# A change to a kernel

A Trainium2 kernel in Tile for eight cores. Each change is traced through the code before it is run; then its result is given, and at the end why.

## The inputs

From the reference program:

~~~python
kernel_name = 'mk_xattn_seq_d2_seqx_r4_f9a3ee'
~~~

The reference program's inputs, by name, type and shape, before any split over the cores:

~~~text
x: bfloat16 [128, 128, 256]
ctx_1024: bfloat16 [128, 128, 256]
mask_1x1xSxS2_fk1: bfloat16 [1, 1, 128, 128]
mask_Bx1x1xS2_fk0: bfloat16 [128, 1, 1, 128]
L0_xattn_mask: bfloat16 [256, 256]
L0_xattn_wq: bfloat16 [128, 16, 3]
L0_xattn_wk: bfloat16 [128, 16, 3]
L0_xattn_wv: bfloat16 [128, 16, 3]
L0_xattn_gamma: bfloat16 [128]
L0_xattn_beta: bfloat16 [128]
L1_xattn_mha1_wq: bfloat16 [256, 256]
L1_xattn_mha1_bq: bfloat16 [256]
L1_xattn_mha1_wk: bfloat16 [256, 256]
L1_xattn_mha1_bk: bfloat16 [256]
L1_xattn_mha1_wv: bfloat16 [256, 256]
L1_xattn_mha1_bv: bfloat16 [256]
L1_xattn_mha1_wo: bfloat16 [256, 256]
L1_xattn_mha1_bo: bfloat16 [256]
L1_xattn_mha2_wq: bfloat16 [256, 256]
L1_xattn_mha2_bq: bfloat16 [256]
L1_xattn_mha2_wk: bfloat16 [256, 256]
L1_xattn_mha2_bk: bfloat16 [256]
L1_xattn_mha2_wv: bfloat16 [256, 256]
L1_xattn_mha2_bv: bfloat16 [256]
L1_xattn_mha2_wo: bfloat16 [256, 256]
L1_xattn_mha2_bo: bfloat16 [256]
L1_xattn_ffn_w1: bfloat16 [256, 1024]
L1_xattn_ffn_b1: bfloat16 [1024]
L1_xattn_ffn_w2: bfloat16 [1024, 256]
L1_xattn_ffn_b2: bfloat16 [256]
L1_xattn_ln1_g: bfloat16 [256]
L1_xattn_ln1_b: bfloat16 [256]
L1_xattn_ln2_g: bfloat16 [256]
L1_xattn_ln2_b: bfloat16 [256]
L1_xattn_ln3_g: bfloat16 [256]
L1_xattn_ln3_b: bfloat16 [256]
~~~

## The kernel

This version passes the check below.

~~~python
from concourse import bass, mybir
from concourse.masks import make_identity
F32 = mybir.dt.float32
BF = mybir.dt.bfloat16
ACT = mybir.ActivationFunctionType
ALU = mybir.AluOpType
AX = mybir.AxisListType
NU = 8
LAG = 4
SHIFT2 = 30.0
SUM_LO, SUM_HI = 1e-30, 1e30
def input_shard_spec():
    ax = ("core_a", "core_b", "hbm")
    return {
        "x": (ax, None, None),
        "ctx_1024": (ax, None, None),
        "mask_Bx1x1xS2_fk0": (ax, None, None, None),
    }
class NS:
    pass
def bc(ap, n):
    return ap.unsqueeze(1).to_broadcast([128, n, ap.shape[1]])
def load_unit(tc, P, u, ins):
    nc = tc.nc
    ts = []
    for n, src in (("xp", "x"), ("cp", "ctx_1024")):
        t = P.io.tile([128, 2, 258], BF, name=n)
        nc.sync.dma_start(out=t[:, :, 1:257], in_=ins[src][bass.ds(2 * u, 2), :, :].rearrange("b c l -> c b l"))
        nc.gpsimd.tensor_copy(t[:, :, 0:258:257], t[:, :, 2:256:253])
        ts.append(t)
    return ts
def setup_a(tc, ins, P):
    nc = tc.nc
    W = NS()
    W.safe = False
    c = P.const
    m8 = c.tile([128, 8], F32, name="m8")
    nc.gpsimd.memset(m8[:], 1.0)
    nc.gpsimd.affine_select(out=m8[:], in_=m8[:], pattern=[[-16, 8]], compare_op=ALU.is_ge, fill=0.0, base=0, channel_multiplier=1)
    nc.gpsimd.affine_select(out=m8[:], in_=m8[:], pattern=[[16, 8]], compare_op=ALU.is_ge, fill=0.0, base=15, channel_multiplier=-1)
    W.ident = c.tile([128, 128], BF, name="ident")
    make_identity(nc, W.ident[:])
    wc = {}
    for n in ("wq", "wk", "wv"):
        wc[n] = c.tile([128, 16, 3], BF, name="w_c" + n)
        nc.scalar.dma_start(out=wc[n][:], in_=ins["L0_xattn_" + n][:, :, :])
    W.io0 = load_unit(tc, P, 0, ins)
    m0 = c.tile([128, 2, 256], BF, name="w_m0")
    nc.sync.dma_start(out=m0[:], in_=ins["L0_xattn_mask"][:, :].rearrange("(t p) k -> p t k", p=128))
    meo = c.tile([128, 2], F32, name="meo")
    W.me, W.mo = meo[:, 0:1], meo[:, 1:2]
    for n in ("wq", "wk", "wv"):
        wt = c.tile([128, 3, 128], BF, name="ct" + n)
        ps = P.ps.tile([128, 3, 128], BF, name="ps_w", tag="a")
        for t in range(3):
            ex = P.tmp.tile([128, 8, 16], BF, name="ex")
            nc.vector.tensor_tensor(out=ex[:], in0=bc(wc[n][:, :, t], 8), in1=m8[:].unsqueeze(2).to_broadcast([128, 8, 16]), op=ALU.mult)
            nc.tensor.transpose(ps[:, t, :], ex[:].rearrange("p g i -> p (g i)"), W.ident[:])
        nc.vector.tensor_copy(wt[:], ps[:])
        setattr(W, "c" + n, wt)
        if n == "wq":
            nc.vector.tensor_reduce(out=meo[:], in_=m8[:].rearrange("p (g e) -> p e g", e=2), axis=AX.X, op=ALU.add)
    e0 = c.tile([128, 2, 256], BF, name="e0")
    nc.scalar.activation(e0[:], m0[:], ACT.Exp, scale=-1e9)
    W.e0 = e0
    W.eps = {}
    for e in (1e-5, 1e-6):
        W.eps[e] = c.tile([128, 1], F32, name="eps%d" % len(W.eps))
        nc.vector.memset(W.eps[e][:], e)
    W.onec = c.tile([128, 1], BF, name="onec")
    nc.vector.memset(W.onec[:], 1.0)
    W.va0 = [c.tile([128, 4, 8, 17], BF, name="va0_%d" % i) for i in range(3)]
    W.va1 = [c.tile([128, 2, 16, 17], BF, name="va1_%d" % i) for i in range(3)]
    W.va2 = [c.tile([128, 2, 16, 17], BF, name="va2_%d" % i) for i in range(3)]
    for v in W.va0 + W.va1 + W.va2:
        nc.vector.memset(v[:, :, :, 16:17], 1.0)
    return W
def setup_b(tc, ins, P, W):
    nc = tc.nc
    c = P.const
    def load(name, shape, ap, eng):
        t = c.tile(shape, BF, name="w_" + name)
        eng.dma_start(out=t[:], in_=ap)
        return t
    W.g0 = load("g0", [128, 128], ins["L0_xattn_gamma"][:].unsqueeze(0).to_broadcast([128, 128]), nc.sync)
    W.b0 = load("b0", [128, 128], ins["L0_xattn_beta"][:].unsqueeze(0).to_broadcast([128, 128]), nc.sync)
    for n in ("wk", "wq", "wv", "wo"):
        setattr(W, "mha1" + n, load("mha1" + n, [128, 2, 256], ins["L1_xattn_mha1_" + n][:, :].rearrange("(t p) f -> p t f", p=128), nc.sync))
    rows = c.tile([28, 128], BF, name="vrows")
    names = ["mha1_bq", "mha1_bk", "mha1_bv", "mha2_bq", "mha2_bk", "mha2_bv", "ln1_g", "ln1_b", "ln2_g", "ln2_b"]
    r = 0
    W.col = {}
    for i, n in enumerate(names):
        nc.sync.dma_start(out=rows[r:r + 2, :], in_=ins["L1_xattn_" + n][:].rearrange("(t p) -> t p", p=128))
        W.col[n] = r
        r += 2
    nc.sync.dma_start(out=rows[r:r + 8, :], in_=ins["L1_xattn_ffn_b1"][:].rearrange("(t p) -> t p", p=128))
    W.col["ffn_b1"] = r
    mb = load("mb", [128, 128], ins["mask_1x1xSxS2_fk1"][0, 0, 0:1, :].to_broadcast([128, 128]), nc.sync)
    brow = c.tile([1, 3, 256], BF, name="brow")
    for i, n in enumerate(("mha1_bo", "mha2_bo", "ffn_b2")):
        nc.sync.dma_start(out=brow[:, i, :], in_=ins["L1_xattn_" + n][:].unsqueeze(0))
    m2 = load("m2", [16, 128], ins["mask_Bx1x1xS2_fk0"][:, 0, 0, :], nc.sync)
    for n in ("wk", "wq", "wv", "wo"):
        setattr(W, "mha2" + n, load("mha2" + n, [128, 2, 256], ins["L1_xattn_mha2_" + n][:, :].rearrange("(t p) f -> p t f", p=128), nc.sync))
    W.w1 = load("w1", [128, 2, 1024], ins["L1_xattn_ffn_w1"][:, :].rearrange("(t p) f -> p t f", p=128), nc.sync)
    W.w2 = load("w2", [128, 8, 256], ins["L1_xattn_ffn_w2"][:, :].rearrange("(t p) f -> p t f", p=128), nc.sync)
    W.g3 = load("g3", [128, 256], ins["L1_xattn_ln3_g"][:].unsqueeze(0).to_broadcast([128, 256]), nc.sync)
    W.b3 = load("b3", [128, 256], ins["L1_xattn_ln3_b"][:].unsqueeze(0).to_broadcast([128, 256]), nc.sync)
    ps = P.ps.tile([128, 28], BF, name="ps_v", tag="a")
    nc.tensor.transpose(ps[:], rows[:], W.ident[0:28, 0:28])
    W.cols = c.tile([128, 28], F32, name="cols")
    nc.vector.tensor_copy(W.cols[:], ps[:])
    colsb = c.tile([128, 28], BF, name="colsb")
    nc.vector.tensor_copy(colsb[:], W.cols[:])
    W.ones2 = c.tile([128, 128], BF, name="ones2")
    nc.vector.memset(W.ones2[:], 0.0)
    nc.vector.memset(W.ones2[0:1, :], 1.0)
    W.brows = c.tile([128, 3, 256], BF, name="brows")
    nc.vector.memset(W.brows[:], 0.0)
    for i, k in enumerate(("mha1", "mha2")):
        ps = P.ps.tile([1, 256], F32, name="ps_b", tag="a")
        cv = W.col[k + "_bv"]
        for t in range(2):
            nc.tensor.matmul(ps[:], colsb[:, cv + t:cv + t + 1], getattr(W, k + "wo")[:, t, :], start=(t == 0), stop=(t == 1))
        nc.vector.tensor_tensor(out=W.brows[0:1, i, :], in0=ps[:], in1=brow[:, i, :], op=ALU.add)
    nc.vector.tensor_copy(W.brows[0:1, 2, :], brow[:, 2, :])
    W.rg, W.rb = {}, {}
    for i, n in ((1, "ln1"), (2, "ln2")):
        W.rg[n] = load("rg" + n, [128, 256], ins["L1_xattn_%s_g" % n][:].unsqueeze(0).to_broadcast([128, 256]), nc.sync)
        t = load("rb" + n, [128, 256], ins["L1_xattn_%s_b" % n][:].unsqueeze(0).to_broadcast([128, 256]), nc.sync)
        ps = P.ps.tile([128, 256], F32, name="ps_r", tag="a")
        nc.tensor.matmul(ps[:], W.ones2[:], W.brows[:, i, :], start=True, stop=True)
        W.rb[n] = c.tile([128, 256], BF, name="rbb" + n)
        nc.vector.tensor_tensor(out=W.rb[n][:], in0=ps[:], in1=t[:], op=ALU.add)
    ps = P.ps.tile([128, 16], BF, name="ps_m2", tag="a")
    nc.tensor.transpose(ps[:], m2[:], W.ident[0:16, 0:16])
    W.m2c = c.tile([128, 16], F32, name="m2c")
    nc.vector.tensor_scalar(W.m2c[:], ps[:], -1e9, -SHIFT2, op0=ALU.mult, op1=ALU.add)
    W.mb = mb
    pieces = (-3992977408.0, -7012352.0, -10240.0)
    assert sum(pieces) == -4e9
    pid3 = c.tile([128, 4], F32, name="pid3")
    nc.gpsimd.iota(pid3[:], pattern=[[-32, 4]], base=0, channel_multiplier=1, allow_small_or_imprecise_dtypes=True)
    sel = c.tile([128, 3, 4], F32, name="sel")
    for i in range(3):
        nc.vector.tensor_scalar(sel[:, i, :], pid3[:], float(i), pieces[i], op0=ALU.is_equal, op1=ALU.mult)
    val = c.tile([128, 1], F32, name="val")
    nc.vector.tensor_reduce(out=val[:], in_=sel[:], axis=AX.XY, op=ALU.add)
    W.crow = c.tile([128, 512], BF, name="crow")
    nc.vector.memset(W.crow[:], 1.0)
    nc.vector.tensor_scalar(W.crow[:], W.crow[:], val[:], None, op0=ALU.mult)
    mm = c.tile([128, 1], F32, name="mm")
    nc.vector.tensor_reduce(out=mm[:], in_=mb[:], axis=AX.X, op=ALU.min)
    W.mmb = c.tile([128, 1], F32, name="mmb")
    nc.vector.tensor_scalar(W.mmb[:], mm[:], 1e9, None, op0=ALU.mult)
def rstd_of(nc, P, W, mv, n, eps):
    ln = P.st.tile([128, 4], F32, name="ln")
    nc.scalar.activation(ln[:, 0:n], mv[:, 0:n, 1], ACT.Ln, bias=W.eps[eps][:])
    rs = P.st.tile([128, 4], F32, name="rs")
    nc.scalar.activation(rs[:, 0:n], ln[:, 0:n], ACT.Exp, scale=-0.5)
    return rs
def masked_pair(nc, P, W, qf, shape, tag):
    qe = P.w.tile(shape, BF, name="qe" + tag)
    qo = P.w.tile(shape, BF, name="qo" + tag)
    nc.vector.tensor_scalar(qe[:], qf[:], W.me, None, op0=ALU.mult)
    nc.gpsimd.tensor_scalar(qo[:], qf[:], W.mo, 1.0, op0=ALU.mult, op1=ALU.mult)
    return qe, qo
def rc_of(P, W, u, o):
    if W.safe:
        return P.st.tile([128, 16], F32, name="src")[:]
    return P.rc[:, 96 * u + o:96 * u + o + 16]
def causal(nc, p, n):
    nc.gpsimd.affine_select(out=p, in_=p, pattern=[[0, n], [1, 128]], compare_op=ALU.is_ge, fill=0.0, base=0, channel_multiplier=-1)
def layer0(tc, P, W, u, ins):
    nc = tc.nc
    xp, cp = W.io0 if u is P.u0 else load_unit(tc, P, u, ins)
    psq = P.ps.tile([128, 2, 256], F32, name="psq", tag="a")
    for t in range(3):
        nc.tensor.matmul(psq[:], W.cwq[:, t, :], xp[:, :, t:t + 256], start=(t == 0), stop=(t == 2))
    qf = P.w.tile([128, 2, 256], BF, name="qf0")
    nc.scalar.copy(qf[:], psq[:])
    qe, qo = masked_pair(nc, P, W, qf, [128, 2, 256], "0")
    yield
    psk = P.ps.tile([128, 2, 256], F32, name="psk", tag="a")
    for t in range(3):
        nc.tensor.matmul(psk[:], W.cwk[:, t, :], cp[:, :, t:t + 256], start=(t == 0), stop=(t == 2))
    kf = P.w.tile([128, 2, 256], BF, name="kf0")
    nc.vector.tensor_copy(kf[:], psk[:])
    yield
    psv = P.ps.tile([128, 4, 128], F32, name="psv", tag="a")
    for b in range(2):
        for kt in range(2):
            for t in range(3):
                nc.tensor.matmul(psv[:, b * 2 + kt, :], cp[:, b, kt * 128 + t:kt * 128 + t + 128], W.cwv[:, t, :], start=(t == 0), stop=(t == 2))
    va = W.va0[0 if W.safe else u % 3]
    nc.scalar.copy(va[:, :, :, 0:16], psv[:].rearrange("p k (h d) -> p k h d", d=16))
    yield
    pt0, pt1 = {}, {}
    sc = float(8.0 ** -0.5)
    def scores0(b):
        ss = [P.ps2.tile([128, 2, 512], F32, name="s2", tag="s") for _ in range(2)]
        for e, q in ((0, qe), (1, qo)):
            for g in range(4):
                r = 32 * g
                nc.tensor.matmul(ss[g // 2][:, g % 2, e * 256:(e + 1) * 256], kf[r:r + 32, b, 0:128], q[r:r + 32, b, :], start=True, stop=True)
        for half in range(2):
            p = P.pt.tile([128, 4, 256], BF, name="pt0")
            nc.scalar.activation(p[:].rearrange("p (g e) q -> p g (e q)", g=2), ss[half][:], ACT.Exp, scale=sc)
            causal(nc, p[:, :, 0:128], 4)
            pt0[b, half] = p
    def scores1():
        ss = [P.ps2.tile([128, 2, 512], F32, name="s2", tag="s") for _ in range(2)]
        for b in range(2):
            for e, q in ((0, qe), (1, qo)):
                for g in range(4):
                    r = 32 * g
                    o = (b * 2 + e) * 128
                    nc.tensor.matmul(ss[g // 2][:, g % 2, o:o + 128], kf[r:r + 32, b, 128:256], q[r:r + 32, b, 128:256], start=True, stop=True)
        for half in range(2):
            p = P.pt.tile([128, 8, 128], BF, name="pt1")
            nc.scalar.activation(p[:].rearrange("p (g e) q -> p g (e q)", g=2), ss[half][:], ACT.Exp, scale=sc)
            causal(nc, p[:], 8)
            pt1[half] = p
    if not W.safe:
        scores1()
        yield
        yield
        scores0(0)
        yield
        yield
        scores0(1)
        yield
        yield
    psc = P.ps.tile([128, 4, 128], BF, name="psc", tag="a")
    for b in range(2):
        for t in range(2):
            nc.tensor.transpose(psc[:, b * 2 + t, :], cp[:, b, 1 + t * 128:129 + t * 128], W.ident[:])
    cT = P.l.tile([128, 4, 128], BF, name="cT")
    nc.vector.tensor_copy(cT[:], psc[:])
    yield
    xr = P.w.tile([128, 4, 128], F32, name="xr")
    mv = P.st.tile([128, 4, 2], F32, name="mv")
    bs = P.st.tile([128, 4, 6], F32, name="bs")
    for b in range(2):
        po = P.ps.tile([128, 16, 17], F32, name="po", tag="a")
        for qt in range(2):
            for h in range(8):
                if W.safe:
                    r, q = 32 * (h // 2), (qe, qo)[h % 2]
                    pT = safe_head(nc, P, W, q[r:r + 32, b, qt * 128:(qt + 1) * 128], kf[r:r + 32, b, :], W.M0[:, qt, :], sc)
                    for kt in range(2):
                        nc.tensor.matmul(po[:, qt * 8 + h, :], pT[:, kt, :], va[:, b * 2 + kt, h, :], start=(kt == 0), stop=(kt == 1))
                    continue
                half, ge = h // 4, h % 4
                o, m = qt * 8 + h, min(3, 8 - h)
                nc.tensor.matmul(po[:, o:o + m, :], pt0[b, half][:, ge, qt * 128:(qt + 1) * 128], va[:, b * 2, h:h + m, :], start=True, stop=(qt == 0))
                if qt == 1:
                    nc.tensor.matmul(po[:, o:o + m, :], pt1[half][:, (ge // 2) * 4 + b * 2 + ge % 2, :], va[:, b * 2 + 1, h:h + m, :], start=False, stop=True)
        psx = P.ps.tile([128, 2, 128], BF, name="psx", tag="a")
        for qt in range(2):
            nc.tensor.transpose(psx[:, qt, :], xp[:, b, 1 + qt * 128:129 + qt * 128], W.ident[:])
        rc = rc_of(P, W, u, 16 * b)
        nc.vector.reciprocal(rc, po[:, :, 16])
        on = P.w.tile([128, 16, 16], F32, name="on0")
        nc.vector.tensor_tensor(out=on[:], in0=po[:, :, 0:16], in1=rc.unsqueeze(2).to_broadcast([128, 16, 16]), op=ALU.mult)
        nc.vector.tensor_tensor(out=xr[:, 2 * b:2 * b + 2, :], in0=psx[:], in1=on[:].rearrange("p (t h) d -> p t (h d)", t=2), op=ALU.add)
        yield
        for qt in range(2):
            nc.vector.bn_stats(out=bs[:, 2 * b + qt, :], in_=xr[:, 2 * b + qt, :])
        for qt in range(2):
            nc.vector.bn_aggr(out=mv[:, 2 * b + qt, :], in_=bs[:, 2 * b + qt, :])
    yield
    rs = rstd_of(nc, P, W, mv, 4, 1e-5)
    yield
    z = P.w.tile([128, 4, 128], BF, name="z0")
    for i in range(4):
        nc.vector.tensor_scalar(z[:, i, :], xr[:, i, :], mv[:, i, 0:1], rs[:, i:i + 1], op0=ALU.subtract, op1=ALU.mult)
    x1 = P.l.tile([128, 4, 128], BF, name="x1")
    nc.vector.tensor_tensor(out=x1[:], in0=z[:], in1=bc(W.g0[:], 4), op=ALU.mult)
    nc.vector.tensor_tensor(out=x1[:], in0=x1[:], in1=bc(W.b0[:], 4), op=ALU.add)
    return x1, cT
def mha(tc, P, W, u, k, xq, xkv, res=None):
    nc = tc.nc
    first = k == "mha1"
    wq, wk, wv, wo = (getattr(W, k + n) for n in ("wq", "wk", "wv", "wo"))
    xq4 = xq[:].rearrange("p (b t) c -> p b t c", b=2)
    xk4 = xkv[:].rearrange("p (b t) c -> p b t c", b=2)
    def proj(w, x4, bias, name):
        ps = P.ps.tile([128, 2, 2, 128], F32, name="psp", tag="a")
        for t in range(2):
            for dt in range(2):
                nc.tensor.matmul(ps[:, t, :, :], w[:, dt, t * 128:(t + 1) * 128], x4[:, :, dt, :], start=(dt == 0), stop=(dt == 1))
        o = P.w.tile([128, 2, 2, 128], BF, name=name)
        cb = W.col[k + bias]
        nc.vector.tensor_tensor(out=o[:].rearrange("p t b c -> p t (b c)"), in0=ps[:].rearrange("p t b c -> p t (b c)"),
                                in1=W.cols[:, cb:cb + 2].unsqueeze(2).to_broadcast([128, 2, 256]), op=ALU.add)
        return o
    qf = proj(wq, xq4, "_bq", "qf" + k)
    yield
    kf = proj(wk, xk4, "_bk", "kf" + k)
    qe, qo = masked_pair(nc, P, W, qf, [128, 2, 2, 128], k)
    yield
    psv = P.ps.tile([128, 2, 256], F32, name="psv1", tag="a")
    for b in range(2):
        for dt in range(2):
            nc.tensor.matmul(psv[:, b, :], xk4[:, b, dt, :], wv[:, dt, :], start=(dt == 0), stop=(dt == 1))
    if first:
        va = W.va1[0 if W.safe else u % 3]
        nc.scalar.copy(va[:, :, :, 0:16], psv[:].rearrange("p b (h d) -> p b h d", d=16))
    else:
        va = W.va2[0 if W.safe else u % 3]
        nc.scalar.copy(va[:, :, :, 0:16], psv[:].rearrange("p b (h d) -> p b h d", d=16))
    yield
    ats = []
    for b in range(2):
        pts = []
        if not W.safe:
            ss = [P.ps2.tile([128, 2, 512], F32, name="s2", tag="s") for _ in range(2)]
            if first:
                for g in range(4):
                    r = 32 * g
                    nc.tensor.matmul(ss[g // 2][:, g % 2, :], W.mb[r:r + 32, :], W.crow[r:r + 32, :], start=True, stop=False)
            for t in range(2):
                for e, q in ((0, qe), (1, qo)):
                    for g in range(4):
                        r = 32 * g
                        o = (t * 2 + e) * 128
                        nc.tensor.matmul(ss[g // 2][:, g % 2, o:o + 128], kf[r:r + 32, t, b, :], q[r:r + 32, t, b, :], start=not first, stop=(not first or (t == 1 and e == 1)))
            bias = W.mmb[:] if first else W.m2c[:, 2 * u + b:2 * u + b + 1]
            for half in range(2):
                p = P.pt.tile([128, 2, 4, 128], BF, name="ptm")
                nc.scalar.activation(p[:].rearrange("p g e q -> p g (e q)"), ss[half][:], ACT.Exp, scale=0.25, bias=bias)
                pts.append(p)
            yield
            yield
        po = P.ps.tile([128, 16, 17], F32, name="po1", tag="a")
        for h in range(16):
            t, g, e = h // 8, (h % 8) // 2, h % 2
            if W.safe:
                r, q = 32 * g, (qe, qo)[e]
                pT = safe_head(nc, P, W, q[r:r + 32, t, b, :], kf[r:r + 32, t, b, :], (W.M1 if first else W.M2[b])[:], 0.25)
                nc.tensor.matmul(po[:, h, :], pT[:, 0, :], va[:, b, h, :], start=True, stop=True)
                continue
            m = min(3, 16 - h)
            nc.tensor.matmul(po[:, h:h + m, :], pts[g // 2][:, g % 2, t * 2 + e, :], va[:, b, h:h + m, :], start=True, stop=True)
        rc = rc_of(P, W, u, (32 if first else 64) + 16 * b)
        nc.vector.reciprocal(rc, po[:, :, 16])
        at = P.w.tile([128, 16, 16], BF, name="at" + k)
        nc.vector.tensor_tensor(out=at[:], in0=po[:, :, 0:16], in1=rc.unsqueeze(2).to_broadcast([128, 16, 16]), op=ALU.mult)
        ats.append(at)
    yield
    psT = P.ps.tile([128, 4, 128], BF, name="psT", tag="a")
    for b in range(2):
        for t in range(2):
            nc.tensor.transpose(psT[:, b * 2 + t, :], ats[b][:, 8 * t:8 * t + 8, :].rearrange("p h d -> p (h d)"), W.ident[:])
    aT = P.w.tile([128, 4, 128], BF, name="aT" + k)
    nc.vector.tensor_copy(aT[:], psT[:])
    yield
    psy = P.ps.tile([128, 2, 256], F32, name="psy", tag="a")
    for b in range(2):
        if first:
            nc.tensor.matmul(psy[:, b, :], W.ones2[:], W.brows[:, 0, :], start=True, stop=False)
            for t in range(2):
                nc.tensor.matmul(psy[:, b, t * 128:(t + 1) * 128], xq[:, b * 2 + t, :], W.ident[:], start=False, stop=False)
        for t in range(2):
            nc.tensor.matmul(psy[:, b, :], aT[:, b * 2 + t, :], wo[:, t, :], start=(not first and t == 0), stop=(t == 1))
    z = yield from norm(tc, P, W, psy, "1" if first else "2", res)
    yield
    name = "ln1" if first else "ln2"
    psz = P.ps.tile([128, 2, 2, 128], BF, name="psz", tag="a")
    for b in range(2):
        for t in range(2):
            nc.tensor.transpose(psz[:, b, t, :], z[:, b, t * 128:(t + 1) * 128], W.ident[:])
    o = P.l.tile([128, 4, 128], BF, name="o" + name)
    o4 = o[:].rearrange("p (b t) c -> p b t c", b=2)
    cg, cb = W.col[name + "_g"], W.col[name + "_b"]
    for t in range(2):
        nc.vector.tensor_scalar(o4[:, :, t, :], psz[:, :, t, :], W.cols[:, cg + t:cg + t + 1], W.cols[:, cb + t:cb + t + 1], op0=ALU.mult, op1=ALU.add)
    rn = P.l.tile([128, 2, 256], BF, name="r" + name, bufs=3)
    nc.gpsimd.tensor_tensor(out=rn[:], in0=z[:], in1=bc(W.rg[name][:], 2), op=ALU.mult)
    nc.gpsimd.tensor_tensor(out=rn[:], in0=rn[:], in1=bc(W.rb[name][:], 2), op=ALU.add)
    return o, rn
def norm(tc, P, W, psy, tag, r):
    nc = tc.nc
    ys = P.w.tile([128, 2, 256], F32, name="ys")
    if r is None:
        nc.scalar.copy(ys[:], psy[:])
    else:
        nc.vector.tensor_tensor(out=ys[:], in0=psy[:], in1=r[:], op=ALU.add)
    yield
    bs = P.st.tile([128, 4, 6], F32, name="bs")
    mv = P.st.tile([128, 4, 2], F32, name="mv")
    for b in range(2):
        nc.vector.bn_stats(out=bs[:, b, :], in_=ys[:, b, :])
    for b in range(2):
        nc.vector.bn_aggr(out=mv[:, b, :], in_=bs[:, b, :])
    yield
    rs = rstd_of(nc, P, W, mv, 2, 1e-6)
    yield
    z = P.w.tile([128, 2, 256], BF, name="z" + tag)
    for b in range(2):
        nc.vector.tensor_scalar(z[:, b, :], ys[:, b, :], mv[:, b, 0:1], rs[:, b:b + 1], op0=ALU.subtract, op1=ALU.mult)
    return z
def ffn(tc, P, W, u, x2, r):
    nc = tc.nc
    x4 = x2[:].rearrange("p (b t) c -> p b t c", b=2)
    hT = P.w.tile([128, 8, 2, 128], BF, name="hT")
    cb = W.col["ffn_b1"]
    for mp in range(4):
        ps = P.ps.tile([128, 2, 2, 128], F32, name="psh", tag="a")
        for i in range(2):
            m = 2 * mp + i
            for dt in range(2):
                nc.tensor.matmul(ps[:, i, :, :], W.w1[:, dt, m * 128:(m + 1) * 128], x4[:, :, dt, :], start=(dt == 0), stop=(dt == 1))
        for i in range(2):
            m = 2 * mp + i
            if W.safe or u >= 4 or mp % 2 == 0:
                nc.scalar.activation(hT[:, m, :, :], ps[:, i, :, :], ACT.Relu, bias=W.cols[:, cb + m:cb + m + 1])
            else:
                nc.vector.tensor_scalar(hT[:, m, :, :], ps[:, i, :, :], W.cols[:, cb + m:cb + m + 1], 0.0, op0=ALU.add, op1=ALU.max)
        yield
    psy = P.ps.tile([128, 2, 256], F32, name="psy", tag="a")
    for b in range(2):
        for m in range(8):
            nc.tensor.matmul(psy[:, b, :], hT[:, m, b, :], W.w2[:, m, :], start=(m == 0), stop=(m == 7))
    z = yield from norm(tc, P, W, psy, "3", r)
    yield
    ot = P.w.tile([128, 514], BF, name="ofin")
    o = ot[:, 0:512].rearrange("p (b l) -> p b l", b=2)
    eng = nc.vector if W.safe or u >= NU - 3 else nc.gpsimd
    eng.tensor_tensor(out=o, in0=z[:], in1=bc(W.g3[:], 2), op=ALU.mult)
    eng.tensor_tensor(out=o, in0=o, in1=bc(W.b3[:], 2), op=ALU.add)
    return ot
def send(tc, P, u, o, out):
    nc = tc.nc
    n = o.shape[1]
    every = P.ev.tile([128, 8, n], BF, name="every%d" % n, tag="e")
    with tc.collective(replica_groups=[list(range(8))], shared_outs=[every[:]], sems=1, stream=u) as cc:
        (recv,) = cc.sems
        inc = cc.remote_dma_broadcast_einops(every[:], o, remote_sem=recv, repeat="R p f -> S p R f")
        cc.wait_inc(recv, inc, acquire=[every[:]])
    dst = out[:, :, :].rearrange("(r n) c l -> n c r l", r=8)
    for b in range(2):
        nc.sync.dma_start(out=dst[2 * u + b], in_=every[:, :, b * 256:(b + 1) * 256])
    return every
def good_parts(tc, P, W, ins, dst):
    nc = tc.nc
    n = 96 * NU
    ok = P.const.tile([128, 8], F32, name="okc")
    tri = P.tmp.tile([128, 2, 256], BF, name="tri", bufs=1)
    nc.gpsimd.memset(tri[:], 1.0)
    nc.gpsimd.affine_select(out=tri[:], in_=tri[:], pattern=[[128, 2], [-1, 256]], compare_op=ALU.is_ge, fill=0.0, base=0, channel_multiplier=1)
    j0 = P.tmp.tile([128, 2, 256], BF, name="j0", bufs=1)
    nc.vector.scalar_tensor_tensor(j0[:], W.e0[:], 1.0, tri[:], op0=ALU.mult, op1=ALU.is_equal, accum_out=ok[:, 0:1])
    nc.vector.memset(ok[:, 1:2], 0.0)
    mf = P.const.tile([128, 128], BF, name="w_mf")
    nc.sync.dma_start(out=mf[:], in_=ins["mask_1x1xSxS2_fk1"][0, 0, :, :])
    nc.vector.scalar_tensor_tensor(j0[:, 0, 0:128], mf[:], 1.0, W.mb[:], op0=ALU.mult, op1=ALU.is_equal, accum_out=ok[:, 2:3])
    junk = P.tmp.tile([128, n], F32, name="junkr")
    nc.vector.tensor_scalar(junk[:], P.rc[:], 1.0 / SUM_HI, 0.0, op0=ALU.is_ge, op1=ALU.add, accum_out=ok[:, 3:4])
    nc.vector.tensor_scalar(junk[:], P.rc[:], 1.0 / SUM_LO, 0.0, op0=ALU.is_le, op1=ALU.add, accum_out=ok[:, 4:5])
    tot = P.st.tile([128, 1], F32, name="tot")
    nc.vector.tensor_reduce(out=tot[:], in_=ok[:, 0:5], axis=AX.X, op=ALU.add)
    nc.vector.tensor_scalar(dst, tot[:].to_broadcast([128, 2]), float(2 * n + 5 * 128), None, op0=ALU.is_equal)
def good_count(tc, P, W, parts):
    nc = tc.nc
    ps = P.ps.tile([1, 8], F32, name="ps_g", tag="a")
    nc.tensor.matmul(ps[:], W.onec[:], parts, start=True, stop=True)
    sm = P.st.tile([1, 1], F32, name="sm")
    nc.vector.tensor_reduce(out=sm[:], in_=ps[:], axis=AX.X, op=ALU.add)
    cnt = P.const.tile([1, 1], mybir.dt.int32, name="cnt")
    nc.vector.tensor_copy(cnt[:], sm[:])
    return cnt
def safe_head(nc, P, W, q, k, mask, scale):
    n = k.shape[1]
    s = P.ps.tile([128, n], F32, name="ss", tag="s")
    nc.tensor.matmul(s[:], q, k, start=True, stop=True)
    lg = P.w.tile([128, n], F32, name="lg")
    nc.vector.scalar_tensor_tensor(lg[:], s[:], scale, mask, op0=ALU.mult, op1=ALU.add)
    mx = P.st.tile([128, 1], F32, name="mx")
    nc.vector.tensor_reduce(out=mx[:], in_=lg[:], axis=AX.X, op=ALU.max)
    nc.vector.tensor_scalar(lg[:], lg[:], mx[:], None, op0=ALU.subtract)
    p = P.w.tile([128, n], BF, name="sp")
    nc.scalar.activation(p[:], lg[:], ACT.Exp)
    pT = P.ps.tile([128, n // 128, 128], BF, name="spT", tag="t")
    for t in range(n // 128):
        nc.tensor.transpose(pT[:, t, :], p[:, t * 128:(t + 1) * 128], W.ident[:])
    o = P.w.tile([128, n // 128, 128], BF, name="pTs")
    nc.vector.tensor_copy(o[:], pT[:])
    return o
def safe_pass(tc, P, W, ins, out):
    nc = tc.nc
    W.safe = True
    W.M0 = P.const.tile([128, 2, 256], F32, name="M0")
    W.M1 = P.const.tile([128, 128], F32, name="M1")
    t0 = P.w.tile([128, 2, 256], BF, name="t0")
    nc.sync.dma_start(out=t0[:], in_=ins["L0_xattn_mask"][:, :].rearrange("(t p) k -> p t k", p=128))
    nc.vector.tensor_scalar(W.M0[:], t0[:], -1e9, None, op0=ALU.mult)
    t1 = P.w.tile([128, 128], BF, name="t1")
    nc.sync.dma_start(out=t1[:], in_=ins["mask_1x1xSxS2_fk1"][0, 0, :, :])
    nc.vector.tensor_scalar(W.M1[:], t1[:], -1e9, None, op0=ALU.mult)
    res = P.const.tile([128, 2 * NU, 256], BF, name="res")
    with tc.For_i(0, NU, 1) as i:
        W.M2 = []
        for b in range(2):
            t2 = P.w.tile([128, 128], BF, name="t2")
            nc.sync.dma_start(out=t2[:], in_=ins["mask_Bx1x1xS2_fk0"][bass.ds(2 * i + b, 1), 0, 0, :].to_broadcast([128, 128]))
            m = P.w.tile([128, 128], F32, name="M2")
            nc.vector.tensor_scalar(m[:], t2[:], -1e9, None, op0=ALU.mult)
            W.M2.append(m)
        g = body(tc, P, W, i, ins)
        try:
            while True:
                next(g)
        except StopIteration as e:
            nc.vector.tensor_copy(res[:, bass.ds(2 * i, 2), :], e.value[:, 0:512].rearrange("p (b l) -> p b l", b=2))
    for u in range(NU):
        send(tc, P, u, res[:, 2 * u:2 * u + 2, :].rearrange("p b l -> p (b l)"), out)
def unit(tc, P, W, u, ins, out):
    o = yield from body(tc, P, W, u, ins)
    yield
    last = u == NU - 1
    if last:
        good_parts(tc, P, W, ins, o[:, 512:514])
    every = send(tc, P, u, o[:] if last else o[:, 0:512], out)
    if last:
        P.cnt = good_count(tc, P, W, every[:, :, 512])
def body(tc, P, W, u, ins):
    x1, cT = yield from layer0(tc, P, W, u, ins)
    yield
    o1, r1 = yield from mha(tc, P, W, u, "mha1", x1, x1)
    yield
    o2, r2 = yield from mha(tc, P, W, u, "mha2", o1, cT, r1)
    yield
    return (yield from ffn(tc, P, W, u, o2, r2))
def run(gens, lag, at_step):
    live, step = [], 0
    gens = list(gens)
    while gens or live:
        if step in at_step:
            at_step[step]()
        if gens and step % lag == 0:
            live.append(gens.pop(0))
        for g in list(live):
            try:
                next(g)
            except StopIteration:
                live.remove(g)
        step += 1
def kernel(tc, ins, outs):
    nc = tc.nc
    P = NS()
    with tc.sbuf_pool(name="const", bufs=1) as P.const:
        with (
            tc.sbuf_pool(name="tmp", bufs=2) as P.tmp,
            tc.sbuf_pool(name="io", bufs=4) as P.io,
            tc.sbuf_pool(name="w", bufs=2) as P.w,
            tc.sbuf_pool(name="l", bufs=4) as P.l,
            tc.sbuf_pool(name="st", bufs=12) as P.st,
            tc.sbuf_pool(name="pt", bufs=6) as P.pt,
            tc.sbuf_pool(name="ev", bufs=3) as P.ev,
            tc.psum_pool(name="ps", bufs=4) as P.ps,
            tc.psum_pool(name="ps2", bufs=2) as P.ps2,
        ):
            P.rc = P.const.tile([128, 96 * NU], F32, name="rcs")
            nc.scalar.preload_act_table_set("natural_log_exp_and_others")
            P.u0 = 0
            W = setup_a(tc, ins, P)
            gens = [unit(tc, P, W, u, ins, outs[0]) for u in range(NU)]
            run(gens, LAG, {4: lambda: setup_b(tc, ins, P, W)})
        good = nc.values_load(P.cnt[:], min_val=0, max_val=1024)
        with tc.If(good < 1024):
            with (
                tc.sbuf_pool(name="s_const", bufs=1) as P.const,
                tc.sbuf_pool(name="s_io", bufs=1) as P.io,
                tc.sbuf_pool(name="s_w", bufs=1) as P.w,
                tc.sbuf_pool(name="s_l", bufs=2) as P.l,
                tc.sbuf_pool(name="s_st", bufs=4) as P.st,
                tc.sbuf_pool(name="s_ev", bufs=2) as P.ev,
                tc.psum_pool(name="s_ps", bufs=2) as P.ps,
            ):
                P.u0 = None
                safe_pass(tc, P, W, ins, outs[0])
~~~

## The check

Each version is built for the chip and then run in the instruction-level simulator with its race detector on. The run must end, and the outputs must be finite and agree with the reference within bounds. A version can fail by a data race, a semaphore race, a deadlock, NaN or inf, wrong values, a read of memory that it has not written, or a refusal by the build. The simulator fills memory that was never written with NaN and refuses most reads of bytes that still belong to an earlier tile. Tile gives a tile its slot at its first write; tiles of one tag take their slots in the order in which the code first writes them, while other ready work may be reordered; a deadlock over slots is found when the kernel is built.

## Change 1, to the kernel above

~~~diff
--- before.py
+++ after.py
@@ -6,7 +6,7 @@
 ALU = mybir.AluOpType
 AX = mybir.AxisListType
 NU = 8
-LAG = 4
+LAG = 3
 SHIFT2 = 30.0
 SUM_LO, SUM_HI = 1e-30, 1e30
 def input_shard_spec():
~~~

### Trace

1. The diff has one hunk: `LAG = 4` becomes `LAG = 3`. It is read only by `run(gens, LAG, ...)`, so unit u now starts at step 3u. No shape, index or bank is edited. The code order of interleaved tiles changes, among them the PSUM tags "a" (bufs=4) and "s" (bufs=2), the tags of io, w, l, st and pt, the hand-rotated `va0/va1/va2` with `u % 3`, and the place of `setup_b` at step 4.

2. Segments of one unit, counted by its `yield`s. In layer0: q 0, k 1, v 2, scores1 3, scores0(0) 5, scores0(1) 7, psc/cT 9, po for b=0 10, po for b=1 11, statistics 12, rstd 13, x1 14. In mha1: qf 15, kf 16, psv 17, scores 18 and 20, po 20 and 22, psT 23, psy/ys 24, z 27, o/rn 28. In mha2: qf 29, kf 30, psv 31, psy 38, z 41, o/rn 42. In ffn: 43 to 51, with psy at 47. Send is 52. Within a step, `for g in list(live)` runs older units first.

3. Does `setup_b` now come too late? It runs at step 4, before that step's segments. The first use of its results is `W.g0` in unit 0's segment 14. Closed.

4. Can `va0[u % 3]` be overwritten early? Unit u reads it last at 3u+11. Unit u+3 writes it in segment 2, at 3u+9+2 = 3u+11. Unit u is older and runs first, so the write follows the read in code and becomes a tracked WAR. `va1` and `va2` have more margin: 22 against 26, and 36 against 40. Closed.

5. io tiles: `xp` is last read at 11, and unit u+4 loads at 12. `pt0` has six slots and four tiles a unit: u+1's b=1 tiles at 3u+10 replace u's b=0 tiles, read at 3u+10 by the older unit. Both fit.

6. `qe0` and `qo0` have two slots. Unit u+2 writes at 3u+6, while unit u still reads at 3u+7 in scores0(1). Is that a cycle? The write must wait, but unit u's matmuls need only tag "s" and pt0 slots, and neither depends on unit u+2's `qe`. Other ready work may be reordered, so this delays without blocking.

7. `ys` has two slots. At step 47 unit 0's ffn tile and unit 3's mha2 tile arrive while unit 7's, written at 45, is read until 48. Unit 7's statistics and z need no PSUM, so those reads can proceed. This one only waits.

8. `cT = P.l.tile(...)` has bufs=4. It is written in segment 9 and read last by mha2 as `xkv`, in `nc.tensor.matmul(psv[:, b, :], xk4[:, b, dt, :], wv[:, dt, :], ...)`, segment 31. Unit 4's cT therefore cannot get a slot until unit 0's segment 31 has run, at step 31, since units 0 to 3 fill the four slots and unit 0's is the first that can be freed.

9. What waits with it? `psc = P.ps.tile([128, 4, 128], BF, name="psc", tag="a")` is written by transposes and released only after `nc.vector.tensor_copy(cT[:], psc[:])`. The psc steps are 3u+9: unit 4 at 21, unit 5 at 24, unit 6 at 27, unit 7 at 30. All four precede step 31. Their transposes need only cp and the identity. Unit 7's cp takes over unit 3's slot, last read at step 18, so nothing holds those transposes back.

10. At step 27 three of the four "a" slots are held. The remaining slot serves other tiles in turn: `po` is released by `reciprocal` and the multiply without needing `psx`, and `psp` is evacuated to w tiles. Unit 0's kf projection at step 30 precedes unit 7's psc, as unit 0 is older. Unit 7's psc then takes the fourth slot.

11. At step 31 unit 0 asks for `psv1`, tag "a". Tiles of one tag are first written in code order, so psv1(0) comes after psc(4), psc(5), psc(6) and psc(7), all unevacuated. psc(4) waits for a cT slot, cT(0) waits for the psv1(0) matmuls, and psv1(0) waits for an "a" slot. Reordering other work cannot break this cycle.

12. Check with the old value: psc fell at 4u+9, so 25, 29, 33 and 37 for units 4 to 7. By step 31 only units 4 and 5 were waiting, leaving two "a" slots, and unit 0's segment 31 freed cT(0). This agrees with the passing version.

13. The rotated buffers and the input reads stay ordered, so no earlier value or race fault appears. The cT/psc/psv1 cycle holds on every schedule and should be reported as a slot deadlock when the kernel is built.

Verdict before the run: it deadlocks (chance of passing: 4 in 100).

### Result

The version deadlocked.

~~~text
concourse.bass_interp.DeadlockException: Deadlock detected!
Tile every512_4584 (needed by I-4586, InstRemoteDMABroadcastHostgenTriggerAnt from kernel.py::439) is waiting for a slot of tag 'e' of pool 'ev' (bufs=3); all of that tag's slots are held by every512_4102, every512_4302, every512_4474.
Tile cT_1404 (needed by I-1405, InstTensorCopy from kernel.py::240) is waiting for a slot of tag 'cT' (without tag= or offset=, a tile's tag is its name) of pool 'l' (bufs=4); all of that tag's slots are held by cT_1122, cT_519, cT_693, cT_886.
Tile psv1_2315 (needed by I-2316, InstMatmult from kernel.py::307) is waiting for a slot of tag 'a' of pool 'ps' (bufs=4); all of that tag's slots are held by psc_1399, psc_1721, psc_2020, psc_2308.
Tile ptm_2490 (needed by I-2491, InstActivation from kernel.py::333) is waiting for a slot of tag 'ptm' (without tag= or offset=, a tile's tag is its name) of pool 'pt' (bufs=6); all of that tag's slots are held by ptm_2190, ptm_2192, ptm_2293, ptm_2295, ptm_2426, ptm_2428.
Tile s2_2571 (needed by I-2573, InstMatmult from kernel.py::323) is waiting for a slot of tag 's' of pool 'ps2' (bufs=2); all of that tag's slots are held by s2_2468, s2_2469.
If the tiles on a line above must be live at the same time, raise bufs= for their tag or give some of them another tag.
Core 0, ins I-1727, InstTensorCopy from kernel.py::240 deadlocked waiting for instruction I-1405, InstTensorCopy from kernel.py::240 to start in instruction I-1727
Core 0, ins I-2026, InstTensorCopy from kernel.py::240 deadlocked waiting for instruction I-1727, InstTensorCopy from kernel.py::240 to start in instruction I-2026
Core 0, ins I-2317, InstMatmult from kernel.py::307 deadlocked waiting for instruction I-2316, InstMatmult from kernel.py::307 to start in instruction I-2317
Core 0, ins I-2318, InstMatmult from kernel.py::307 deadlocked waiting for instruction I-2317, InstMatmult from kernel.py::307 to start in instruction I-2318
[cut]
~~~

## Trying a fix

Step 11 found this fault. `cT_1404` waits while `cT_519`, `cT_693`, `cT_886` and `cT_1122` hold tag `cT`; `psv1_2315` waits while `psc_1399`, `psc_1721`, `psc_2020` and `psc_2308` hold tag `a`. `LAG = 3` set it off; the repair tried here lets early `cT` copies finish.

~~~diff
--- before.py
+++ after.py
@@ -237,5 +237,5 @@
         for t in range(2):
             nc.tensor.transpose(psc[:, b * 2 + t, :], cp[:, b, 1 + t * 128:129 + t * 128], W.ident[:])
-    cT = P.l.tile([128, 4, 128], BF, name="cT")
+    cT = P.l.tile([128, 4, 128], BF, name="cT", bufs=6)
     nc.vector.tensor_copy(cT[:], psc[:])
     yield
~~~

With six `cT` slots, only units 6 and 7 wait with `psc`, at steps 27 and 30, leaving two `a` slots for `psv1` at step 31. That is the passing version's margin. The cost is 2 KiB per partition on roughly 203 KiB of pools, below about 208 KiB. The `rln1` tile of unit 3, at step 37, waits for a read at step 38 that does not depend on it. Space or a hidden slot cycle is the remaining risk. Chance of passing: 86 in 100.

The patched version passed the check.

The run confirms that six `cT` slots end the deadlock at `LAG = 3`; the patched version was not run on a chip. The patch cures the fault and keeps the whole change. It gives up 2 KiB per partition of SBUF. The pool total of roughly 203 KiB is a recount that the run did not print. Another place to mend is where `psc` is transposed: nearer to mha2, it would hold no PSUM slot so early, but `cp` would live longer and need more than its four slots. With four, unit 4's `cp` would wait for unit 0's late transposes, while unit 4's `psk`, which needs that `cp`, stands before them in tag "a": another cycle.

## Why change 1 failed

The deciding rule is the check's own: tiles of one tag are first written in code order, so `psv1` cannot pass a `psc` that stands before it. The four `psc` tiles of units 4 to 7 therefore take all four slots of tag "a" first, and the first of them can be released only into the `cT` slot that `psv1`'s matmuls would free.

Before the change, `LAG = 4` protected the same lines: only two `psc` tiles that still waited for a `cT` slot stood ahead of unit 0's `psv1`, and two slots of tag "a" stayed in use. The `every512`, `ptm` and `s2` lines are likely consequences.

On a chip. The build stops while the instructions are being ordered, so no program exists and nothing reaches a chip.

The trace in hindsight. Step 11 decided it, on the counts of steps 8 to 10. The message prints two of the three links of the cycle. The third, that unit 0's `cT` is released only after the `psv1` matmuls, is read from the code in step 8.

Steps 8 to 11 hold, and so does step 12's count of two waiting `psc` tiles at the old lag. The pass of the patched version supports the count: with two more `cT` slots, two `psc` tiles wait instead of four. The waits of steps 6 and 7 do not appear among the printed slots, and the patched version passes with both left in place.

To carry over. When the lag between interleaved generators shrinks, count for each PSUM tile whose evacuation needs a bounded SBUF tag how many can pile up before the older unit's last read of that tag, and whether that reader itself needs the same PSUM tag.
